# A change to a kernel

A Trainium2 kernel in raw Bass. Each change is traced through the code before it is run; then its result is given, and at the end why.

## The inputs

From the reference program:

~~~python
kernel_name = 'mk_conv_preact_d1_conv_nhwc32_d18857'
_drawn_inputs = setup_inputs
def setup_inputs(seed: int = 0):
    np.random.seed(seed)
    _w = jnp.asarray
    def _rec_inputs():
        import jax
        import jax.numpy as jnp
        _gk = jax.random.key(seed)
        x = 7.22e-05 + 1 * jax.random.normal(jax.random.fold_in(_gk, 1), (32, 256, 32, 32), jnp.float32)
        return x
    x = _rec_inputs()
    def _L0_conv_setup():
        import jax, jax.numpy as jnp
        import numpy as np
        B, C, W, H = (32, 256, 32, 32)
        key = jax.random.key(seed)
        ks = jax.random.split(key, 9)
        s = 1.0 / np.sqrt(C)
        return {'x': jax.random.normal(ks[0], (B, C, W, H), dtype=jnp.float32), 'Wq': jax.random.normal(ks[1], (C, C), dtype=jnp.float32) * s, 'bq': jax.random.normal(ks[2], (C,), dtype=jnp.float32) * 0.01, 'Wk': jax.random.normal(ks[3], (C, C), dtype=jnp.float32) * s, 'bk': jax.random.normal(ks[4], (C,), dtype=jnp.float32) * 0.01, 'Wv': jax.random.normal(ks[5], (C, C), dtype=jnp.float32) * s, 'bv': jax.random.normal(ks[6], (C,), dtype=jnp.float32) * 0.01, 'rel_h': jax.random.normal(ks[7], (1, C, 1, H), dtype=jnp.float32), 'rel_w': jax.random.normal(ks[8], (1, C, W, 1), dtype=jnp.float32)}
    _L0_conv_all = _L0_conv_setup()
    _L0_conv_in = {k: v for k, v in _L0_conv_all.items() if k in ('Wq', 'bq', 'Wk', 'bk', 'Wv', 'bv', 'rel_h', 'rel_w', )}
    del _L0_conv_all
    return {
        "x": x,
        "L0_conv_Wq": _L0_conv_in["Wq"],
        "L0_conv_bq": _L0_conv_in["bq"],
        "L0_conv_Wk": _L0_conv_in["Wk"],
        "L0_conv_bk": _L0_conv_in["bk"],
        "L0_conv_Wv": _L0_conv_in["Wv"],
        "L0_conv_bv": _L0_conv_in["bv"],
        "L0_conv_rel_h": _L0_conv_in["rel_h"],
        "L0_conv_rel_w": _L0_conv_in["rel_w"],
    }
def setup_inputs(seed=0):
    import zlib
    import numpy as np
    out = dict(_drawn_inputs(seed))
    spreads = {}
    factors = {'L0_conv_bk': 8.0, 'L0_conv_bv': 7.532}
    for name, (base, spread) in spreads.items():
        noise = np.random.default_rng([zlib.crc32(name.encode()), seed]).standard_normal(out[name].shape)
        drawn = base * np.exp(spread * noise) if base else spread * noise
        out[name] = jnp.asarray(drawn.astype(out[name].dtype))
    for name, factor in factors.items():
        out[name] = (out[name] * factor).astype(out[name].dtype)
    return out
~~~

## The kernel

This version passes the check below. Lines that stand in the diff are not repeated here, as marked.

~~~python
from contextlib import ExitStack
import concourse.bass as bass
from concourse import mybir
F32 = mybir.dt.float32
F32R = mybir.dt.float32r
ALU = mybir.AluOpType
ACT = mybir.ActivationFunctionType
AX = mybir.AxisListType
P = 128
GROUPS = 16
EPS = 1e-5
# ... lines 12 to 26 stand in the diff
    n = USES[part].index(use)
    if part == "ahead":
# ... lines 29 to 36 stand in the diff
    N = W * H
    KC = C // P
    T = N // P
# ... lines 40 to 49 stand in the diff
        def sb(name, shape, dt=F32):
            return ctx.enter_context(nc.sbuf_tensor(name, shape, dt))
        def sem(name):
            return ctx.enter_context(nc.semaphore(name))
        z_hi = sb("z_hi", [P, 2, KC, N], F32R)
        z_lo = sb("z_lo", [P, 2, KC, N], F32R)
        u_hi = sb("u_hi", [P, KC, N], F32R)
# ... lines 57 to 64 stand in the diff
        wvt_lo = sb("wvt_lo", [P, KC, C], F32R)
        front = sb("front", [P, KC, N])
# ... lines 67 to 72 stand in the diff
        wk_sb = sb("wk_sb", [P, KC, C])
        wv_sb = sb("wv_sb", [P, KC, C])
        bq_sb = sb("bq_sb", [P, KC])
        bv_sb = sb("bv_sb", [P, KC])
        rel_sb = sb("rel_sb", [P, KC, H + W])
        relq_sb = sb("relq_sb", [P, KC, H + W])
        relh_kb = sb("relh_kb", [P, KC, H])
        kb_sb = sb("kb_sb", [P, KC])
        ident = sb("ident", [P, P])
        share = sb("share", [P, P])
        power = sb("power", [P, GROUPS])
        part = sb("part", [P, 2, GROUPS])
        mean = sb("mean", [P, GROUPS])
        var_eps = sb("var_eps", [P, GROUPS])
        rstd = sb("rstd", [P, GROUPS])
        neg_max = sb("neg_max", [P, 2])
        row_sum = sb("row_sum", [P, 2])
        row_inv = sb("row_inv", [P, 2])
        scores = [ctx.enter_context(nc.psum_tensor(f"scores{i}", [P, N], F32)) for i in range(2)]
        sums = ctx.enter_context(nc.psum_tensor("sums", [P, KC, HALF], F32))
        stage = [ctx.enter_context(nc.psum_tensor(f"stage{i}", [P, Q], F32)) for i in range(2)]
        weights_in = sem("weights_in")
        x_in = sem("x_in")
        resid_in = [sem(f"resid_in{h}") for h in range(2)]
        stored = [sem(f"stored{h}") for h in range(2)]
        const_ready = sem("const_ready")
        prep_mm = sem("prep_mm")
        prep_hi = sem("prep_hi")
        prep_read = sem("prep_read")
        sum_done = sem("sum_done")
        sumsq_done = sem("sumsq_done")
        stat_mm = sem("stat_mm")
        centred = sem("centred")
        squared = sem("squared")
        rstd_done = sem("rstd_done")
        z_scaled = [sem(f"z_scaled{k}") for k in range(KC)]
        z_hi_done = sem("z_hi_done")
        z_lo_done = [sem(f"z_lo_done{k}") for k in range(KC)]
        u_mm = sem("u_mm")
        u_hi_done = sem("u_hi_done")
        u_ready = sem("u_ready")
        v_mm = sem("v_mm")
        v_hi_done = sem("v_hi_done")
        scores_ready = sem("scores_ready")
# ... lines 117 to 125 stand in the diff
        def bank_of(use, part):
            return stage[USES[part].index(use) % 2]
        def by_group(ap):
# ... lines 129 to 134 stand in the diff
            return whole(ap).rearrange("p (w g r) -> p g w r", g=GROUPS, r=H // GROUPS)
        block = ctx.enter_context(nc.Block())
        @block.sync
        def _(sp):
# ... lines 139 to 166 stand in the diff
            def prepare_a():
                pe.wait_ge(weights_in, 16 * WEIGHT_LOADS)
                for m in range(KC):
                    for k in range(KC):
                        mm = pe.matmul(scores[0][:, m * C:(m + 1) * C], wq_sb[:, k, m * P:(m + 1) * P], wk_sb[:, k, :],
                                       start=(k == 0), stop=(k == KC - 1))
                mm.then_inc(prep_mm, 1)
            def prepare_rest():
                for k in range(KC):
                    for c in range(KC):
                        at = HALF + k * C + c * P
                        mm = pe.transpose(scores[0][:, at:at + P], wv_sb[:, c, k * P:(k + 1) * P], ident[:])
                mm.then_inc(prep_mm, 1)
                for m in range(KC):
                    for k in range(KC):
                        pe.matmul(sums[:, 0, m:m + 1], wk_sb[:, k, m * P:(m + 1) * P], bq_sb[:, k:k + 1],
                                  start=(k == 0), stop=(k == KC - 1))
                for m in range(KC):
                    at = m * (H + W)
                    for k in range(KC):
                        mm = pe.matmul(sums[:, 1, at:at + H + W], wq_sb[:, k, m * P:(m + 1) * P], rel_sb[:, k, :],
                                       start=(k == 0), stop=(k == KC - 1))
                mm.then_inc(prep_mm, 1)
            def stage_bank(use):
                if not isinstance(use, int) or use >= 2:
                    pe.wait_ge(stage_read, use - 1)
            def group_stat(b, nb, which, part_of):
                pe.wait_ge(sumsq_done if which is VAR else sum_done, nb + 1)
                stage_bank(stage_use(b, which, part_of))
                pe.matmul(bank_of(which, part_of)[:, 0:GROUPS], share[:], part[:, int(which is VAR), :],
                          start=True, stop=True).then_inc(stat_mm, 1)
            def u_chunk(b, nb, z, c, part_of):
# ... lines 199 to 212 stand in the diff
                for j in range(2):
                    dst = bank_of(("v", c), part_of)[:, j * C:(j + 1) * C]
                    pos = slice((2 * c + j) * P, (2 * c + j + 1) * P)
                    for k in range(KC):
                        pe.matmul(dst, z_hi[:, z, k, pos], wvt_hi[:, k, :], start=(k == 0), stop=False)
                        pe.matmul(dst, z_hi[:, z, k, pos], wvt_lo[:, k, :], start=False, stop=False)
                        mm = pe.matmul(dst, z_lo[:, z, k, pos], wvt_hi[:, k, :], start=False, stop=(k == KC - 1))
                mm.then_inc(v_mm, 1)
            def score_tile(b, z, s, first):
                if not first or s >= 2:
                    pe.wait_ge(exp_done, b * T + s - 1)
                i = slice(s * P, (s + 1) * P)
                dst = [scores[s % 2][:, n * HALF:(n + 1) * HALF] for n in range(2)]
                for k in range(KC):
                    if s % TH == 0:
                        pe.wait_ge(u_ready, b * 4 + 2 * (s // TH) + k + 1)
                    for w, m in ((u_hi, z_hi), (u_hi, z_lo), (u_lo, z_hi)):
                        for n in range(2):
# ... lines 231 to 278 stand in the diff
                            u_chunk(b, b + (c < 2), (z + (c < 2)) % 2, c, part_of)
                        elif kind == "v":
                            v_chunk(b, z, c, part_of)
                        else:
                            group_stat(b, b + 1, MEAN if kind == "mean" else VAR, part_of)
            pe.wait_ge(const_ready, 4)
            group_stat(0, 0, MEAN, "ahead")
            prepare_a()
            group_stat(0, 0, VAR, "ahead")
            prepare_rest()
            pe.wait_ge(prep_read, 2)
            u_chunk(0, 0, 0, 0, "ahead")
            u_chunk(0, 0, 0, 1, "ahead")
# ... lines 292 to 304 stand in the diff
                for tile, src in ((wq_sb, w_q), (wk_sb, w_k), (wv_sb, w_v)):
                    act.dma_start(tile[:], src.rearrange("(k p) c -> p k c", p=P)).then_inc(weights_in, 16)
                for tile, src in ((bq_sb, b_q), (bv_sb, b_v)):
                    for k in range(KC):
                        act.dma_start(tile[:, k:k + 1], src.rearrange("(k p a) -> k p a", p=P, a=1)[k]).then_inc(weights_in, 16)
                act.dma_start(rel_sb[:, :, 0:H], rel_h.rearrange("a (k p) b h -> p k (a b h)", p=P)).then_inc(weights_in, 16)
                act.dma_start(rel_sb[:, :, H:], rel_w.rearrange("a (k p) w b -> p k (a w b)", p=P)).then_inc(weights_in, 16)
                act.preload_act_table(ACT.Exp)
            def prepare_high():
                for n, dst in enumerate((at_hi, wvt_hi)):
                    act.wait_ge(prep_mm, n + 1)
                    act.activation(whole(dst[:]), scores[0][:, n * HALF:(n + 1) * HALF], ACT.Copy).then_inc(prep_hi, 1)
            def square(nb, prologue=False):
                for k in range(KC):
                    act.wait_ge(centred, k + 1 if prologue else nb * KC + KC)
                    act.activation(squares[:, k], front[:, k], ACT.Square).then_inc(squared, 1)
            def z_high(nb, z, first):
# ... lines 322 to 328 stand in the diff
                act.wait_ge(stage_read, use + 1)
                if free is not None:
                    act.wait_ge(scores_ready, free)
                act.activation(u_hi[:, m, n * HALF:(n + 1) * HALF], u_sum[:, c % 2, :], ACT.Copy).then_inc(u_hi_done, 1)
            def v_high(b, c, part_of):
                act.wait_ge(v_mm, b * 4 + c + 1)
                if part_of not in ("ahead", "first"):
# ... lines 336 to 386 stand in the diff
                for n, (hi, lo) in enumerate(((at_hi, at_lo), (wvt_hi, wvt_lo))):
                    dve.wait_ge(prep_hi, n + 1)
                    dve.tensor_tensor(whole(lo[:]), scores[0][:, n * HALF:(n + 1) * HALF], whole(hi[:]).bitcast(F32),
                                      ALU.subtract).then_inc(prep_read, 1)
            def prepare_bias():
                dve.wait_ge(prep_mm, 3)
                dve.tensor_copy(kb_sb[:], sums[:, 0, 0:KC]).then_inc(prep_read, 1)
                dve.tensor_copy(whole(relq_sb[:]), sums[:, 1, 0:KC * (H + W)]).then_inc(prep_read, 1)
                dve.wait_ge(prep_read, 4)
                dve.tensor_tensor(relh_kb[:], relq_sb[:, :, 0:H], kb_sb[:].unsqueeze(2).to_broadcast([P, KC, H]),
# ... lines 397 to 405 stand in the diff
            def sum_squares(nb):
                dve.wait_ge(squared, nb * KC + KC)
                dve.tensor_reduce(part[:, 1, :], grouped_sum_view(squares[:]), AX.XY, ALU.add).then_inc(sumsq_done, 1)
            def read_mean(nb, part_of):
                dve.wait_ge(stat_mm, nb * 2 + 1)
                dve.tensor_copy(mean[:], bank_of(MEAN, part_of)[:, 0:GROUPS]).then_inc(stage_read, 1)
            def centre(nb, k, use):
                dve.wait_ge(stage_read, use + 1)
                f = by_group(front[:, k, :])
                dve.tensor_tensor(f, f, over_positions(mean[:]), ALU.subtract).then_inc(centred, 1)
            def read_var(nb, part_of):
                dve.wait_ge(stat_mm, nb * 2 + 2)
                dve.tensor_scalar(var_eps[:], bank_of(VAR, part_of)[:, 0:GROUPS], EPS, None, ALU.add).then_inc(stage_read, 1)
            def z_low(nb, z, k):
                dve.wait_ge(z_hi_done, nb * KC + k + 1)
                dve.tensor_tensor(z_lo[:, z, k, :], front[:, k, :], z_hi[:, z, k, :].bitcast(F32),
                                  ALU.subtract).then_inc(z_lo_done[k], 1)
            def u_add(b, c, part_of):
                n, m = c // 2, c % 2
                dve.wait_ge(u_mm, b * 4 + c + 1)
                if part_of == "ahead":
                    dve.wait_ge(prep_read, 5 + m + 1)
                else:
                    dve.wait_ge(u_ready, b * 4 + c - 1)
                dve.tensor_tensor(u_sum[:, c % 2, :], bank_of(("u", c), part_of)[:], r_bias[:, m, n * HALF:(n + 1) * HALF],
                                  ALU.add).then_inc(stage_read, 1)
            def u_low_ahead(c):
                dve.wait_ge(u_hi_done, c + 1)
                dve.tensor_tensor(u_lo[:, c, 0:HALF], u_sum[:, c, :], u_hi[:, c, 0:HALF].bitcast(F32),
                                  ALU.subtract).then_inc(u_ready, 1)
            def v_low(b, c, part_of):
                dve.wait_ge(v_hi_done, b * 4 + c + 1)
# ... lines 438 to 475 stand in the diff
                        elif kind == "v":
                            v_low(b, c, part_of)
                        elif kind == "mean":
                            read_mean(b + 1, part_of)
                        else:
                            read_var(b + 1, part_of)
# ... lines 482 to 489 stand in the diff
                            z_low(b + 1, (z + 1) % 2, 0)
            sum_x(0)
            read_mean(0, "ahead")
            for k in range(KC):
                centre(0, k, stage_use(0, MEAN, "ahead"))
            sum_squares(0)
            read_var(0, "ahead")
            prepare_low()
            dve.wait_ge(rstd_done, 1)
            f0 = by_group(front[:, 0, :])
            dve.tensor_tensor(f0, f0, over_positions(rstd[:]), ALU.mult).then_inc(z_scaled[0], 1)
            prepare_bias()
            z_low(0, 0, 0)
            z_low(0, 0, 1)
            for c in range(2):
                prepare_r(c)
                u_add(0, c, "ahead")
                u_low_ahead(c)
            v_low(0, 0, "ahead")
# ... lines 509 to 521 stand in the diff
                pool.memset(ident[:], 0.0).then_inc(const_ready, 1)
                pool.memset(share[:], 1.0 / COUNT).then_inc(const_ready, 1)
                pool.memset(power[:], -0.5).then_inc(const_ready, 1)
                pool.wait_ge(const_ready, 3)
                pool.affine_select(out=ident[:], in_=ident[:], compare_op=ALU.not_equal, fill=1.0, base=0,
                                   pattern=[[-1, P]], channel_multiplier=1).then_inc(const_ready, 1)
            def centre(nb, use):
                pool.wait_ge(stage_read, use + 1)
                f = by_group(front[:, 1, :])
                pool.tensor_tensor(f, f, over_positions(mean[:]), ALU.subtract).then_inc(centred, 1)
            def scale_z(nb, use, blocks=range(KC)):
                pool.wait_ge(stage_read, use + 1)
                pool.tensor_tensor(rstd[:], var_eps[:], power[:], ALU.pow).then_inc(rstd_done, 1)
                pool.wait_ge(rstd_done, nb + 1)
                for k in blocks:
                    f = by_group(front[:, k, :])
                    pool.tensor_tensor(f, f, over_positions(rstd[:]), ALU.mult).then_inc(z_scaled[k], 1)
            def z_low(nb, z):
                pool.wait_ge(z_hi_done, nb * 2 + 2)
                pool.tensor_tensor(z_lo[:, z, 1, :], front[:, 1, :], z_hi[:, z, 1, :].bitcast(F32),
                                   ALU.subtract).then_inc(z_lo_done[1], 1)
            def u_low(b, c):
                n, m = c // 2, c % 2
                at = slice(n * HALF, (n + 1) * HALF)
                pool.wait_ge(u_hi_done, b * 4 + c + 1)
                pool.tensor_tensor(u_lo[:, m, at], u_sum[:, c % 2, :], u_hi[:, m, at].bitcast(F32),
                                   ALU.subtract).then_inc(u_ready, 1)
            def batch(b, z, part_of="middle"):
                u_low(b, 2)
                u_low(b, 3)
                if part_of != "last":
                    centre(b + 1, stage_use(b, MEAN, part_of))
                    scale_z(b + 1, stage_use(b, VAR, part_of))
                    z_low(b + 1, (z + 1) % 2)
                    u_low(b + 1, 0)
                    u_low(b + 1, 1)
# ... lines 558 to 566 stand in the diff
    import concourse.bacc as bacc
    from concourse.bass_utils import run_bass_kernel_spmd
    names = ["x", "L0_conv_Wq", "L0_conv_bq", "L0_conv_Wk", "L0_conv_Wv", "L0_conv_bv", "L0_conv_rel_h", "L0_conv_rel_w"]
    nc = bacc.Bacc("TRN2", target_bir_lowering=False, num_devices=1)
    arrays, args = {}, []
    for name in names:
        a = np.ascontiguousarray(inputs[name])
        arrays[f"in_{name}"] = a
        args.append(nc.dram_tensor(f"in_{name}", a.shape, mybir.dt.from_np(a.dtype), kind="ExternalInput").ap())
    x = inputs["x"]
    args.append(nc.dram_tensor("out", x.shape, mybir.dt.from_np(np.dtype(x.dtype)), kind="ExternalOutput").ap())
    attention_block(nc, *args)
    result = run_bass_kernel_spmd(nc, [arrays], core_ids=[0])
    return result.results[0]["out"]
~~~

## The check

Each version is built for the chip and then run in the instruction-level simulator with its race detector on. The run must end, and the outputs must be finite and agree with the reference within bounds. A version can fail by a data race, a semaphore race, a deadlock, NaN or inf, wrong values, a read of memory that it has not written, or a refusal by the build. The simulator fills memory that was never written with NaN and refuses most reads of bytes that still belong to an earlier tile.

## Change 1, to the kernel above

~~~diff
--- before.py
+++ after.py
@@ -12,15 +12,14 @@
 STEPS = 8
 MEAN, VAR = ("mean", 0), ("var", 0)
 NEXT = [MEAN, VAR, ("u", 0), ("u", 1)]
-MIDDLE = {0: [("u", 2)], 1: [("u", 3), ("v", 0), MEAN], 2: [("v", 1)], 3: [("v", 2), VAR],
-          4: [("v", 3)], 5: [("u", 0)], 6: [("u", 1)], 7: []}
+MIDDLE = {0: [("u", 2)], 1: [("u", 3), MEAN], 2: [("v", 0)], 3: [("v", 1), VAR],
+          4: [("v", 2)], 5: [("u", 0)], 6: [("u", 1)], 7: [("v", 3)]}
 AHEAD = [*NEXT, ("v", 0), ("v", 1)]
-SLOTS = {"first": {**MIDDLE, 1: [("u", 3), MEAN], 2: [("v", 2)], 3: [VAR]}, "middle": MIDDLE,
+SLOTS = {"first": {**MIDDLE, 2: [], 3: [VAR]}, "middle": MIDDLE,
          "last": {s: [use for use in uses if use not in NEXT] for s, uses in MIDDLE.items()}}
-def in_order(slots, first_turned):
-    return [use for s in range(STEPS) for use in [("turn", s, 0), ("turn", s, 1)] * (s >= first_turned) + slots[s]]
-USES = {"ahead": AHEAD, "first": in_order(SLOTS["first"], 1), "middle": in_order(MIDDLE, 0),
-        "last": in_order(SLOTS["last"], 0), "tail": [("turn", 0, 0), ("turn", 0, 1)]}
+def in_order(slots):
+    return [use for s in range(STEPS) for use in slots[s]]
+USES = {"ahead": AHEAD, **{part: in_order(slots) for part, slots in SLOTS.items()}}
 PER_BATCH = len(USES["middle"])
 BEYOND = len(USES["ahead"]) + len(USES["first"]) - PER_BATCH
 def stage_use(b, use, part):
@@ -29,8 +28,6 @@
         return n
     if part == "first":
         return len(AHEAD) + n
-    if part == "tail":
-        n -= len(NEXT)
     return b * PER_BATCH + BEYOND + n
 def attention_block(nc, x, w_q, b_q, w_k, w_v, b_v, rel_h, rel_w, out):
     B, C, W, H = x.shape
@@ -40,10 +37,15 @@
     HALF = N // 2
     TH = T // 2
     Q = P * 4
+    Q32 = 32
+    QUADS = P // Q32
+    MOVES = QUADS * QUADS * 16
+    PAIRS = T // 2
+    UNITS = T
     WEIGHT_LOADS = 5 + 2 * KC
     COUNT = C * W * H // GROUPS
     assert KC == 2 and T == STEPS and HALF == Q and B % 2 == 0
-    assert PER_BATCH % 2 == 0 and all(len(uses) % 2 == 0 for uses in USES.values())
+    assert all(len(uses) % 2 == 0 for uses in USES.values())
     x_dram = x.rearrange("b (k p) w h -> b p k (w h)", p=P)
     out_dram = out.rearrange("b (k p) w h -> b p k (w h)", p=P)
     with ExitStack() as ctx:
@@ -57,8 +59,8 @@
         u_lo = sb("u_lo", [P, KC, N], F32R)
         v_hi = sb("v_hi", [P, T, C], F32R)
         v_lo = sb("v_lo", [P, T, C], F32R)
-        pt_hi = sb("pt_hi", [P, 2, T, HALF], F32R)
-        pt_lo = sb("pt_lo", [P, 2, T, HALF], F32R)
+        pt_hi = sb("pt_hi", [P, 2, 2, HALF], F32R)
+        pt_lo = sb("pt_lo", [P, 2, 2, HALF], F32R)
         at_hi = sb("at_hi", [P, KC, C], F32R)
         at_lo = sb("at_lo", [P, KC, C], F32R)
         wvt_hi = sb("wvt_hi", [P, KC, C], F32R)
@@ -67,6 +69,8 @@
         squares = sb("squares", [P, KC, N])
         resid = sb("resid", [P, 2, KC, HALF])
         probs = sb("probs", [P, 2, N])
+        blocks = sb("blocks", [P, 2, T, QUADS, 2 * Q32])
+        pt_raw = sb("pt_raw", [P, 2, T, HALF])
         u_sum = sb("u_sum", [P, 2, HALF])
         r_bias = sb("r_bias", [P, KC, N])
         wq_sb = sb("wq_sb", [P, KC, C])
@@ -117,9 +121,11 @@
         max_done = sem("max_done")
         exp_done = sem("exp_done")
         inv_done = sem("inv_done")
-        probs_ready = sem("probs_ready")
+        normed = sem("normed")
         turned = sem("turned")
+        moved = [sem(f"moved{m}") for m in range(PAIRS)]
         pt_hi_done = sem("pt_hi_done")
+        pt_lo_done = sem("pt_lo_done")
         pv_done = sem("pv_done")
         out_ready = sem("out_ready")
         stage_read = sem("stage_read")
@@ -129,6 +135,8 @@
             return ap.rearrange("p (w g r) -> p w g r", g=GROUPS, r=H // GROUPS)
         def over_positions(stat):
             return stat.unsqueeze(1).unsqueeze(3).to_broadcast([P, W, GROUPS, H // GROUPS])
+        def by_tile(ap):
+            return ap.rearrange("p (i s r) -> p s i r", s=TH, r=Q32)
         def whole(ap):
             return ap.rearrange("p k n -> p (k n)")
         def grouped_sum_view(ap):
@@ -139,28 +147,44 @@
             sp.dma_start(front[:], x_dram[0]).then_inc(x_in, 16)
             for h in range(2):
                 sp.dma_start(resid[:, h], x_dram[0, :, :, h * HALF:(h + 1) * HALF]).then_inc(resid_in[h], 16)
+            def move_pair(b, m):
+                h, slot = m // 2, m % 2
+                sp.wait_ge(turned, b * T + 2 * m + 2)
+                for i in range(QUADS):
+                    at = slice(i * P + slot * 2 * Q32, i * P + (slot + 1) * 2 * Q32)
+                    for j in range(QUADS):
+                        sp.dma_start(pt_raw[j * Q32:(j + 1) * Q32, h, :, at],
+                                     blocks[i * Q32:(i + 1) * Q32, slot, :, j, :]).then_inc(moved[m], 16)
             def store(b, h):
                 sp.wait_ge(out_ready, b * 4 + 2 * h + 2)
                 sp.dma_start(out_dram[b, :, :, h * HALF:(h + 1) * HALF], resid[:, h]).then_inc(stored[h], 16)
-                sp.wait_ge(stored[h], b * 16 + 16)
-            def batch(b, first=False, last=False):
-                if not last:
-                    for k in range(KC):
-                        sp.wait_ge(z_lo_done[k], b + 1)
-                    sp.dma_start(front[:], x_dram[b + 1]).then_inc(x_in, 16)
+            def load_resid(b, h):
+                sp.wait_ge(stored[h], b * 16)
+                sp.dma_start(resid[:, h], x_dram[b, :, :, h * HALF:(h + 1) * HALF]).then_inc(resid_in[h], 16)
+            def batch(b, first=False):
+                move_pair(b, 0)
                 if not first:
-                    for h in range(2):
-                        store(b - 1, h)
-                        sp.dma_start(resid[:, h], x_dram[b, :, :, h * HALF:(h + 1) * HALF]).then_inc(resid_in[h], 16)
+                    store(b - 1, 0)
+                move_pair(b, 1)
+                if not first:
+                    load_resid(b, 0)
+                move_pair(b, 2)
+                if not first:
+                    store(b - 1, 1)
+                move_pair(b, 3)
+                if not first:
+                    load_resid(b, 1)
             batch(0, first=True)
-            with sp.Fori(0, B // 2 - 1) as pair:
+            with sp.Fori(0, B // 2 - 2) as pair:
                 batch(pair * 2 + 1)
                 batch(pair * 2 + 2)
-            batch(B - 1, last=True)
+            for b in range(B - 3, B):
+                batch(b)
             store(B - 1, 0)
             for k in range(KC):
                 sp.wait_ge(out_ready, (B - 1) * 4 + KC + k + 1)
                 sp.dma_start(out_dram[B - 1, :, k, HALF:], resid[:, 1, k]).then_inc(stored[1], 16)
+            sp.wait_ge(stored[0], (B - 1) * 16 + 16)
             sp.wait_ge(stored[1], (B - 1) * 16 + KC * 16)
         @block.tensor
         def _(pe):
@@ -199,14 +223,14 @@
                 n, m = c // 2, c % 2
                 stage_bank(stage_use(b, ("u", c), part_of))
                 dst = bank_of(("u", c), part_of)
-                at = slice(n * HALF, (n + 1) * HALF)
+                half = [by_tile(zz[:, z, k, n * HALF:(n + 1) * HALF]) for zz in (z_hi, z_lo) for k in range(KC)]
                 for k in range(KC):
                     if c == 0:
                         pe.wait_ge(z_lo_done[k], nb + 1)
                     w = slice(m * P, (m + 1) * P)
-                    pe.matmul(dst[:], at_hi[:, k, w], z_hi[:, z, k, at], start=(k == 0), stop=False)
-                    pe.matmul(dst[:], at_hi[:, k, w], z_lo[:, z, k, at], start=False, stop=False)
-                    mm = pe.matmul(dst[:], at_lo[:, k, w], z_hi[:, z, k, at], start=False, stop=(k == KC - 1))
+                    pe.matmul(dst[:], at_hi[:, k, w], half[k], start=(k == 0), stop=False)
+                    pe.matmul(dst[:], at_hi[:, k, w], half[KC + k], start=False, stop=False)
+                    mm = pe.matmul(dst[:], at_lo[:, k, w], half[k], start=False, stop=(k == KC - 1))
                 mm.then_inc(u_mm, 1)
             def v_chunk(b, z, c, part_of):
                 stage_bank(stage_use(b, ("v", c), part_of))
@@ -231,48 +255,31 @@
                             mm = pe.matmul(dst[n], w[:, k, i], m[:, z, k, n * HALF:(n + 1) * HALF],
                                            start=(k == 0 and w is u_hi and m is z_hi), stop=(k == KC - 1 and w is u_lo))
                 mm.then_inc(scores_ready, 1)
-            def turn_tile(b, s, part_of):
-                pe.wait_ge(probs_ready, b * T + s)
-                for q in range(2):
-                    stage_bank(stage_use(b, ("turn", s, q), part_of))
-                    dst = bank_of(("turn", s, q), part_of)
-                    for j in range(4):
-                        at = (4 * q + j) * P
-                        mm = pe.transpose(dst[:, j * P:(j + 1) * P], probs[:, (s + 1) % 2, at:at + P], ident[:])
-                    mm.then_inc(turned, 1)
             def value_product(b, s, part_of):
-                quarter, h = (s + 3) % 4, 0 if s in (0, 5, 6, 7) else 1
-                if s == 5:
-                    pe.wait_ge(stage_read, stage_use(b, ("v", 3), part_of) + 1)
+                n, quarter = b * UNITS + s - 6, (s - 6) % 4
+                slot = s % 2
+                if s == 6:
+                    pe.wait_ge(stage_read, stage_use(b, ("v", 2), part_of) + 1)
                     if part_of != "first":
                         pe.wait_ge(out_ready, b * 4)
                 if s == 1:
-                    pe.wait_ge(stage_read, stage_use(b, ("turn", 0, 1), part_of) + 1)
+                    pe.wait_ge(stage_read, stage_use(b - 1, ("v", 3), "last") + 1 if part_of == "tail" else stage_use(b, ("u", 2), part_of))
+                if s == 2:
                     pe.wait_ge(out_ready, b * 4 - 2)
-                for j in range(2 * quarter, 2 * quarter + 2):
+                pe.wait_ge(pt_lo_done, n + 1)
+                for j in range(2):
+                    t = 2 * quarter + j
                     for c in range(KC):
                         w = slice(c * P, (c + 1) * P)
-                        pe.matmul(sums[:, c, :], v_hi[:, j, w], pt_hi[:, h, j, :], start=(j == 0), stop=False)
-                        pe.matmul(sums[:, c, :], v_hi[:, j, w], pt_lo[:, h, j, :], start=False, stop=False)
-                        mm = pe.matmul(sums[:, c, :], v_lo[:, j, w], pt_hi[:, h, j, :], start=False, stop=(j == T - 1))
+                        pe.matmul(sums[:, c, :], v_hi[:, t, w], pt_hi[:, slot, j, :], start=(t == 0), stop=False)
+                        pe.matmul(sums[:, c, :], v_hi[:, t, w], pt_lo[:, slot, j, :], start=False, stop=False)
+                        mm = pe.matmul(sums[:, c, :], v_lo[:, t, w], pt_hi[:, slot, j, :], start=False, stop=(t == T - 1))
                 mm.then_inc(pv_done, 1)
-            def last_value_product():
-                pe.wait_ge(stage_read, stage_use(B, ("turn", 0, 1), "tail") + 1)
-                pe.wait_ge(out_ready, B * 4 - 2)
-                for c in range(KC):
-                    for j in range(T):
-                        w = slice(c * P, (c + 1) * P)
-                        pe.matmul(sums[:, c, :], v_hi[:, j, w], pt_hi[:, 1, j, :], start=(j == 0), stop=False)
-                        pe.matmul(sums[:, c, :], v_hi[:, j, w], pt_lo[:, 1, j, :], start=False, stop=False)
-                        mm = pe.matmul(sums[:, c, :], v_lo[:, j, w], pt_hi[:, 1, j, :], start=False, stop=(j == T - 1))
-                    mm.then_inc(pv_done, 4 // KC)
             def batch(b, z, part_of="middle"):
                 first = part_of == "first"
                 for s in range(STEPS):
                     score_tile(b, z, s, first)
-                    if not first or s > 0:
-                        turn_tile(b, s, part_of)
-                    if not first or s >= 5:
+                    if not first or s >= 6:
                         value_product(b, s, part_of)
                     for kind, c in SLOTS[part_of][s]:
                         if kind == "u":
@@ -292,13 +299,14 @@
             v_chunk(0, 0, 0, "ahead")
             v_chunk(0, 0, 1, "ahead")
             batch(0, 0, "first")
-            with pe.Fori(0, B // 2 - 1) as pair:
+            with pe.Fori(0, B // 2 - 2) as pair:
                 batch(pair * 2 + 1, 1)
                 batch(pair * 2 + 2, 0)
+            batch(B - 3, 1)
+            batch(B - 2, 0)
             batch(B - 1, 1, "last")
-            value_product(B, 0, "tail")
-            turn_tile(B, 0, "tail")
-            last_value_product()
+            for s in range(6):
+                value_product(B, s, "tail")
         @block.scalar
         def _(act):
             def prepare():
@@ -322,7 +330,7 @@
                 for k in range(KC):
                     act.wait_ge(z_scaled[k], nb + 1)
                     if k == 0 and not first:
-                        act.wait_ge(scores_ready, (nb - 1) * T)
+                        act.wait_ge(scores_ready, (nb - 1) * T + 1)
                     act.activation(z_hi[:, z, k, :], front[:, k, :], ACT.Copy).then_inc(z_hi_done, 1)
             def u_high(b, c, use, free):
                 n, m = c // 2, c % 2
@@ -336,51 +344,67 @@
                     act.wait_ge(pv_done, b * 8 - 3 + c)
                 act.activation(v_hi[:, 2 * c:2 * c + 2, :].rearrange("p j c -> p (j c)"),
                                bank_of(("v", c), part_of)[:], ACT.Copy).then_inc(v_hi_done, 1)
-            def turned_high(b, s, part_of):
-                t = (s - 1) % T
-                for q in range(2):
-                    act.wait_ge(turned, (b * T + s) * 2 - 1 + q)
-                    if q == 0 and t % TH == 0 and part_of != "first":
-                        act.wait_ge(pv_done, b * 8 - 4 + t)
-                    at = slice((t % TH) * P, (t % TH + 1) * P)
-                    act.activation(pt_hi[:, t // TH, 4 * q:4 * q + 4, at],
-                                   bank_of(("turn", s, q), part_of)[:].rearrange("p (j i) -> p j i", j=4), ACT.Copy).then_inc(pt_hi_done, 1)
+            def turned_high(b, s):
+                n, slot = b * UNITS + s - 5, (s - 5) % 2
+                h, quarter = (0 if s in (0, 5, 6, 7) else 1), (s - 5) % 4
+                if quarter == 0:
+                    landed = (b + 1 if s == 5 else b) * MOVES
+                    act.wait_ge(moved[2 * h], landed)
+                    act.wait_ge(moved[2 * h + 1], landed)
+                if not isinstance(n, int) or n >= 2:
+                    act.wait_ge(pv_done, n - 1)
+                act.activation(pt_hi[:, slot], pt_raw[:, h, 2 * quarter:2 * quarter + 2, :], ACT.Copy).then_inc(pt_hi_done, 1)
             def exponent(b, s, first):
                 act.wait_ge(max_done, b * T + s + 1)
                 if not first or s >= 2:
-                    act.wait_ge(turned, (b * T + s) * 2 - 2)
+                    act.wait_ge(turned, b * T + s - 1)
                 act.activation(probs[:, s % 2, :], scores[s % 2][:], ACT.Exp, bias=neg_max[:, s % 2:s % 2 + 1],
                                accum_out=row_sum[:, s % 2:s % 2 + 1]).then_inc(exp_done, 1)
-            def batch(b, z, part_of="middle"):
+            def normalise(b, s):
+                act.wait_ge(inv_done, b * T + s + 1)
+                act.activation(probs[:, s % 2, :], probs[:, s % 2, :], ACT.Copy,
+                               scale=row_inv[:, s % 2:s % 2 + 1]).then_inc(normed, 1)
+            def load_x(nb):
+                for k in range(KC):
+                    act.wait_ge(z_lo_done[k], nb)
+                act.dma_start(front[:], x_dram[nb]).then_inc(x_in, 16)
+            def batch(b, z, part_of="middle", load=True):
                 first, last = part_of == "first", part_of == "last"
                 for s in range(STEPS):
-                    if not first or s > 0:
-                        turned_high(b, s, part_of)
+                    if not first or s >= 5:
+                        turned_high(b, s)
+                    if s == 6 and load:
+                        load_x(b + 2)
                     exponent(b, s, first)
-                    if s == 2 and not last:
-                        square(b + 1)
+                    normalise(b, s)
                     for kind, c in SLOTS[part_of][s]:
                         if kind == "u":
                             u_high(b + (c < 2), c, stage_use(b, (kind, c), part_of),
                                    b * T + 4 if c < 2 else None if first else b * T)
                         elif kind == "v":
                             v_high(b, c, part_of)
+                    if s == 2 and not last:
+                        square(b + 1)
                     if s == 4 and not last:
                         z_high(b + 1, (z + 1) % 2, first)
             prepare()
             square(0, prologue=True)
             prepare_high()
             z_high(0, 0, True)
+            load_x(1)
             for c in range(2):
                 u_high(0, c, stage_use(0, ("u", c), "ahead"), None)
             for c in range(2):
                 v_high(0, c, "ahead")
             batch(0, 0, "first")
-            with act.Fori(0, B // 2 - 1) as pair:
+            with act.Fori(0, B // 2 - 2) as pair:
                 batch(pair * 2 + 1, 1)
                 batch(pair * 2 + 2, 0)
-            batch(B - 1, 1, "last")
-            turned_high(B, 0, "tail")
+            batch(B - 3, 1)
+            batch(B - 2, 0, load=False)
+            batch(B - 1, 1, "last", load=False)
+            for s in range(5):
+                turned_high(B, s)
         @block.vector
         def _(dve):
             def prepare_low():
@@ -397,9 +421,13 @@
                                   ALU.add).then_inc(prep_read, 1)
             def prepare_r(m):
                 dve.wait_ge(prep_read, 5)
-                dve.tensor_tensor(r_bias[:, m, :].rearrange("p (w h) -> p w h", w=W),
-                                  relq_sb[:, m, H:].unsqueeze(2).to_broadcast([P, W, H]),
-                                  relh_kb[:, m, :].unsqueeze(1).to_broadcast([P, W, H]), ALU.add).then_inc(prep_read, 1)
+                for n in range(2):
+                    rows = relq_sb[:, m, H + n * (W // 2):H + (n + 1) * (W // 2)].rearrange("p (i s) -> p s i", s=TH)
+                    for t in range(TH):
+                        bias = dve.tensor_tensor(r_bias[:, m, n * HALF + t * P:n * HALF + (t + 1) * P].rearrange("p (i r) -> p i r", r=H),
+                                                 rows[:, t].unsqueeze(2).to_broadcast([P, QUADS, H]),
+                                                 relh_kb[:, m, :].unsqueeze(1).to_broadcast([P, QUADS, H]), ALU.add)
+                bias.then_inc(prep_read, 1)
             def sum_x(nb):
                 dve.wait_ge(x_in, nb * 16 + 16)
                 dve.tensor_reduce(part[:, 0, :], grouped_sum_view(front[:]), AX.XY, ALU.add).then_inc(sum_done, 1)
@@ -438,38 +466,45 @@
                 at = slice(2 * c, 2 * c + 2)
                 dve.tensor_tensor(v_lo[:, at, :].rearrange("p j c -> p (j c)"), bank_of(("v", c), part_of)[:],
                                   v_hi[:, at, :].rearrange("p j c -> p (j c)").bitcast(F32), ALU.subtract).then_inc(stage_read, 1)
-            def turned_low(b, s, part_of):
-                t = (s - 1) % T
-                for q in range(2):
-                    at = slice((t % TH) * P, (t % TH + 1) * P)
-                    dve.wait_ge(pt_hi_done, (b * T + s) * 2 - 1 + q)
-                    dve.tensor_tensor(pt_lo[:, t // TH, 4 * q:4 * q + 4, at],
-                                      bank_of(("turn", s, q), part_of)[:].rearrange("p (j i) -> p j i", j=4),
-                                      pt_hi[:, t // TH, 4 * q:4 * q + 4, at].bitcast(F32), ALU.subtract).then_inc(stage_read, 1)
+            def turned_low(b, s):
+                n, slot = b * UNITS + s - 5, (s - 5) % 2
+                h, quarter = (0 if s in (0, 5, 6, 7) else 1), (s - 5) % 4
+                dve.wait_ge(pt_hi_done, n + 1)
+                dve.tensor_tensor(pt_lo[:, slot], pt_raw[:, h, 2 * quarter:2 * quarter + 2, :], pt_hi[:, slot].bitcast(F32),
+                                  ALU.subtract).then_inc(pt_lo_done, 1)
+            def turn(b, s, first):
+                m, slot = s // 2, (s // 2) % 2
+                if s % 2 == 0 and (not first or m >= 2):
+                    dve.wait_ge(moved[(m + 2) % PAIRS], (b + 1 if m >= 2 else b) * MOVES)
+                dve.wait_ge(normed, b * T + s + 1)
+                at = slice((s % 2) * Q32, (s % 2 + 1) * Q32)
+                dve.transpose(blocks[:, slot].rearrange("p t j r -> p (t j) r")[:, :, at],
+                              probs[:, s % 2, :].rearrange("p (j r) -> p j r", r=Q32)).then_inc(turned, 1)
             def row_max(b, s):
                 dve.wait_ge(scores_ready, b * T + s + 1)
                 dve.tensor_reduce(neg_max[:, s % 2:s % 2 + 1], scores[s % 2][:], AX.X, ALU.max, negate=True).then_inc(max_done, 1)
-            def normalise(b, s):
+            def invert(b, s):
                 at = slice(s % 2, s % 2 + 1)
                 dve.wait_ge(exp_done, b * T + s + 1)
                 dve.reciprocal(row_inv[:, at], row_sum[:, at]).then_inc(inv_done, 1)
-                dve.wait_ge(inv_done, b * T + s + 1)
-                dve.tensor_scalar(probs[:, s % 2, :], probs[:, s % 2, :], row_inv[:, at], None, ALU.mult).then_inc(probs_ready, 1)
-            def finish(b, h, last=False):
+            def finish(b, h):
                 dve.wait_ge(resid_in[h], b * 16 + 16)
+                dve.wait_ge(pv_done, b * UNITS + 4 * h + 4)
                 for c in range(KC):
-                    dve.wait_ge(pv_done, b * 8 + 4 * h + (4 // KC * (c + 1) if last else 4))
                     dve.scalar_tensor_tensor(out=resid[:, h, c, :], in0=sums[:, c, :], scalar=bv_sb[:, c:c + 1],
                                              in1=resid[:, h, c, :], op0=ALU.add, op1=ALU.add).then_inc(out_ready, 1)
             def batch(b, z, part_of="middle"):
                 first, last = part_of == "first", part_of == "last"
                 for s in range(STEPS):
                     row_max(b, s)
-                    if not first or s > 0:
-                        turned_low(b, s, part_of)
-                    normalise(b, s)
-                    if not first and s in (0, 4):
+                    if not first or s >= 5:
+                        turned_low(b, s)
+                    invert(b, s)
+                    if not first and s in (1, 5):
                         finish(b - 1, s // 4)
+                    if s == 2 and not last:
+                        centre(b + 1, 0, stage_use(b, MEAN, part_of))
+                    turn(b, s, first)
                     for kind, c in SLOTS[part_of][s]:
                         if kind == "u":
                             u_add(b + (c < 2), c, part_of)
@@ -482,8 +517,6 @@
                     if not last:
                         if s == 0 and not first:
                             sum_x(b + 1)
-                        if s == 1:
-                            centre(b + 1, 0, stage_use(b, MEAN, part_of))
                         if s == 2:
                             sum_squares(b + 1)
                         if s == 4:
@@ -509,13 +542,18 @@
             sum_x(1)
             v_low(0, 1, "ahead")
             batch(0, 0, "first")
-            with dve.Fori(0, B // 2 - 1) as pair:
+            with dve.Fori(0, B // 2 - 2) as pair:
                 batch(pair * 2 + 1, 1)
                 batch(pair * 2 + 2, 0)
+            batch(B - 3, 1)
+            batch(B - 2, 0)
             batch(B - 1, 1, "last")
+            turned_low(B, 0)
+            turned_low(B, 1)
             finish(B - 1, 0)
-            turned_low(B, 0, "tail")
-            finish(B - 1, 1, last=True)
+            for s in range(2, 5):
+                turned_low(B, s)
+            finish(B - 1, 1)
         @block.gpsimd
         def _(pool):
             def prepare():
@@ -558,9 +596,11 @@
             prepare()
             scale_z(0, stage_use(0, VAR, "ahead"), [1])
             batch(0, 0, "first")
-            with pool.Fori(0, B // 2 - 1) as pair:
+            with pool.Fori(0, B // 2 - 2) as pair:
                 batch(pair * 2 + 1, 1)
                 batch(pair * 2 + 2, 0)
+            batch(B - 3, 1)
+            batch(B - 2, 0)
             batch(B - 1, 1, "last")
 def kernel(**inputs):
     import numpy as np
~~~

### Trace

1. Hunks in order.
- Slot tables: `turn` uses leave the stage banks and v chunks move.
- Constants: `Q32`, `QUADS`=4, `MOVES`=256, `PAIRS`=4, `UNITS`=8.
- Buffers: `pt_hi`/`pt_lo` shrink; `blocks` and `pt_raw` are added.
- Semaphores: `normed`, `moved[4]` and `pt_lo_done` replace `probs_ready`.
- SP: `move_pair`, reordered stores and residual loads; the `front` load leaves SP.
- PE: `u_chunk` reads a permuted z; `value_product` is rescheduled; `turn_tile` goes.
- ACT: `turned_high` reads `pt_raw`; it gains `normalise` and `load_x`; the `z_high` wait is +1.
- DVE: permuted `r_bias`, 32x32 `turn`, `invert`, later `finish` and `centre`.
- Loops: 14 pairs, then three peeled batches.

2. Space. `pt_hi`+`pt_lo` were 65536 bytes and are now 16384. `blocks` is 2·8·4·64·4 = 16384 and `pt_raw` is 2·8·512·4 = 32768. The net growth is zero. PSUM is untouched: 4 score banks, 2 sums, 2 stage.

3. Stage counting. Ahead has 6 uses, first has 8 (u2,u3,MEAN,VAR,v2,u0,u1,v3), middle 10, last 6. BEYOND = 4, so batch 1 starts at 14 = 6+8. The total is 14+300+6 = 320. The tail wait is 310+4+5+1 = 320. All sizes are even, so `bank_of` parity agrees with the global index, and DVE reads in slot order.

4. Does the permutation come back right? `by_tile` puts old column i·128+t·32+r at t·128+i·32+r. `r_bias` uses rows w' = 4i+t at the same column, which matches. Tile t therefore has query i·128+t·32+r on partition 32i+r. The DVE page says its transpose works in 32x32 blocks, so `blocks[32i+c, key block, r]` results. `move_pair` sends quadrant i, block j to partitions 32j.., columns `i * P + slot * 2 * Q32` of width 64; with t = 2·slot+s%2 that is i·128+t·32+r, the original order. Both DMA sides are [32, 8, 64], and partitions come from dim 0 only, as the Trainium skill on SBUF requires. Scores, values and output agree.

5. `blocks` reuse. `turn(b,0)` waits `moved[2]` ≥ b·256, the last reader of slot 0. `turn(b,4)` waits `moved[0]` ≥ (b+1)·256. Slot 1 uses `moved[3]` and `moved[1]` likewise. In batch 0 only m≥2 waits, on 256, the completed first move. `move_pair(b,m)` waits `turned` ≥ 8b+2m+2, so both tiles are written.

6. Could `moved` totals mix between batches? Sixteen DMAs give 16·16 = 256, and every wait is for a whole total. The next move on `moved[0]` needs `turned` of the next batch, after DVE's wait at tile 4 and ACT's at step 5. `moved[2]` of b+1 follows `turn(b+1,0)`. The DMA page's warning about partial increments is met by waiting for the full sum.

7. `pt_raw` overwrite. Half 0 is read by units at steps 5, 6, 7 and next step 0. `move_pair(b+1,0)` waits for turn 1 of b+1, which DVE issues after `turned_low(b+1,0)`, itself after `pt_hi_done`. Half 1 is read at steps 1..4, and `move_pair(b+1,2)` waits for turn 5. DVE is a strict FIFO queue and the move's count comes from a later DVE instruction, so the reads precede.
Landing: step 5 waits `moved[0]`,`moved[1]` ≥ (b+1)·256; step 1 waits `moved[2]`,`moved[3]` ≥ b·256.

8. Units. Conversion n = 8b+s-5 and product n = 8b+s-6. Batch 0: conversions 0,1,2 at steps 5,6,7; products 0,1 at 6,7. Slots: (s-5)%2 one step earlier equals s%2. Reuse waits `pv_done` ≥ n-1, which covers product n-2. Tail: products 250..255 and conversions 251..255; 250 came from `turned_low(31,7)`. The final `pv_done` is 256, as `finish(31,1)` wants.

9. v and sums. Product at step 6 waits v2; v3 is first read at step 1, whose wait `stage_use(b,u2)` counts all earlier uses, v3 included. Overwrite of v0..v3 waits `pv_done` 8b-3..8b, that is, products of steps 2..5, each issued on PE before the matching v chunk. Sums: step 2 waits `out_ready` 4b-2, step 6 waits 4b; `finish` at steps 1 and 5 provides them.

10. Is there a cycle at DVE step 1? `finish(b-1,0)` needs product (b,1), which needs `turned_low(b,0)`, already issued, and older stage reads. At step 5, product (b,5) needs `turned_low(b,4)`. `turned_high(b,6)` needs `pv_done` 8b, again product (b,5). At step 2 ACT's `v_high` needs product (b,2) and `finish(b-1,0)`, then `square` needs both centres; DVE centre waits on its own step-1 read. Within its batches SP's stores ask only for finishes preceding the turns it has passed or about to be passed. Nothing closes a ring.

11. z and front. v3 of b-1 now reads z after score tile 7, so the buffer may only be rewritten after it; `(nb - 1) * T + 1` waits for score (b,0), later on PE. `load_x(b+2)` waits both `z_lo_done` ≥ b+2, which follow `z_hi_done` and the scaling. Loads: 1 in the prologue, 2..31 from batches 0..29. The prologue load waits for DVE's two z_low calls, which do not depend on ACT's later work. DVE's hidden lines 482-489 hold some step conditions and are not judged.

12. probs and statistics. `exponent` waits `turned` 8b+s-1, the turn of s-2. `normalise` waits `inv_done`, behind `exp_done`; `turn` waits `normed`. `row_inv` is rewritten at s+2, after DVE's own wait on `normed` of s. A [P,1] scale is legal on ACT. `r_bias` has eight writes per `prepare_r` call with one increment on the last, FIFO on DVE.

13. Residuals. `load_resid(b,h)` waits `stored[h]` ≥ 16b, after store b-1. Final counts are 512 and 496+32, matching the waits. Loops cover 1..28 then 29,30,31 on all engines.

14. Operand forms. The moving operand has three free dims of 4·4·32 = 512 elements into one flat 2 KiB bank; the transpose writes 32 runs with stride 64. The Trainium skill does not say whether the builder demands equal ranks, and that remains the main doubt.

15. Forecast: no ordering fault or index error is found. The riskiest access is the move DMA into `pt_raw` over data ACT and DVE read; `sp.wait_ge(turned, b * T + 2 * m + 2)` closes it. The version should pass, with builder checks on the new shapes as the remaining risk.

Verdict before the run: it passes the check (chance of passing: 77 in 100).

### Result

The version passed the check. It also gave the right result on a Trainium2 chip.

## Why change 1 passed

A near version deadlocked:

~~~text
DeadlockException: Deadlock detected!
simulate(): machine quiescent with 13 timeline(s) still parked — deadlock:
  The program has branches, so an instruction said to be still to come may never run.
  Core 0: PE is stuck at I-2505 (EventSemaphore, just before kernel.py:276): stage_read (Sem140) is 320 and must be >= 324. Everything found on this core that adds to it has run; DVE I-4096 (TensorTensor, kernel.py:469) is the last in program order.
  Core 0: SP is stuck at I-591 (DMACopy, kernel.py:162): out_ready (Sem139) is 124 and must be >= 126. DVE I-4103 (TensorScalarPtr, kernel.py:496) would add 1, but DVE is stuck at it; 3 more instructions would add to it.
  Core 0: DVE
~~~

From that version to this one:

~~~diff
--- before.py
+++ after.py
@@ -148,8 +148,6 @@
             for h in range(2):
                 sp.dma_start(resid[:, h], x_dram[0, :, :, h * HALF:(h + 1) * HALF]).then_inc(resid_in[h], 16)
-            def move_pair(b, m, first):
+            def move_pair(b, m):
                 h, slot = m // 2, m % 2
-                if slot == 0 and not first:
-                    sp.wait_ge(pt_lo_done, b * UNITS - UNITS + 4 * h + 4)
                 sp.wait_ge(turned, b * T + 2 * m + 2)
                 for i in range(QUADS):
@@ -165,14 +163,14 @@
                 sp.dma_start(resid[:, h], x_dram[b, :, :, h * HALF:(h + 1) * HALF]).then_inc(resid_in[h], 16)
             def batch(b, first=False):
-                move_pair(b, 0, first)
+                move_pair(b, 0)
                 if not first:
                     store(b - 1, 0)
-                move_pair(b, 1, first)
+                move_pair(b, 1)
                 if not first:
                     load_resid(b, 0)
-                move_pair(b, 2, first)
+                move_pair(b, 2)
                 if not first:
                     store(b - 1, 1)
-                move_pair(b, 3, first)
+                move_pair(b, 3)
                 if not first:
                     load_resid(b, 1)
@@ -266,5 +264,5 @@
                         pe.wait_ge(out_ready, b * 4)
                 if s == 1:
-                    pe.wait_ge(stage_read, stage_use(b, ("u", 2), part_of))
+                    pe.wait_ge(stage_read, stage_use(b - 1, ("v", 3), "last") + 1 if part_of == "tail" else stage_use(b, ("u", 2), part_of))
                 if s == 2:
                     pe.wait_ge(out_ready, b * 4 - 2)
@@ -309,5 +307,5 @@
             batch(B - 1, 1, "last")
             for s in range(6):
-                value_product(B, s, "last")
+                value_product(B, s, "tail")
         @block.scalar
         def _(act):
~~~

The riskiest place is the tail: `value_product(B, s, "tail")` at step 1 reads the last v chunk of batch 31, so it must wait until DVE has read that chunk's stage bank. The slot tables give 6 uses ahead, 8 in the first batch, 10 in each of batches 1 to 30 and 6 in the last, 320 in all. The passing line uses `stage_use(b - 1, ("v", 3), "last") + 1`, which is 310 + 4 + 5 + 1 = 320, a count that is reached.

The near version called the same function with "last" and waited on `stage_use(b, ("u", 2), part_of)`. For b = 32 that is 320 + 4 + 0 = 324. Its message says exactly this: `stage_read` is 320 and must be >= 324, and everything that adds to it has run. PE therefore never issues product 251. The other two stalls follow. `finish(B - 1, 0)` waits for `pv_done` 252, which likely is where DVE stands at I-4103, and SP's store waits for `out_ready` 126 while it is 124.

In batches 1 to 31 the older expression is right, because the uses before u2 of batch b include v3 of batch b-1. The deciding rule comes from the code and the message: a wait may ask for no more than the program's increments.

The trace in hindsight. Step 3 decided it: it summed the stage uses to 320 and recounted the tail wait to the same number, the point where the near version hung. Steps 8, 9 and 10 add the unit counts, the v chunk's readers and the absence of a ring, and their numbers recount correctly.

Step 1 is false in "the `front` load leaves SP": the load of `x_dram[0]` stays on SP, and only those for batches 1 to 31 move to ACT.

The pass settles step 14's doubt about unequal operand ranks for these shapes. Step 11 is false in calling DVE's lines 482 to 489 hidden: the hunk `@@ -482,8 +517,6 @@` prints all eight. They hold the `sum_x`, `centre` and `sum_squares` conditions and could have been judged; the run shows no fault there.

To carry over. When a software pipeline gains a tail that calls a loop body's function for a batch that does not exist, recompute each wait's threshold in that tail and compare it with the total number of increments in the program.
